# A change to a kernel

A Trainium2 kernel in Tile. Each change is traced through the code before it is run; then its result is given, and at the end why.

## The inputs

From the reference program:

~~~python
kernel_name = 'mk_recurrent_d1_jaxref_r4_bd9711'
_drawn_inputs = setup_inputs
def setup_inputs(seed: int=0):
    np.random.seed(seed)
    _w = jnp.asarray
    def _L0_attn_setup():
        import jax, jax.numpy as jnp
        import numpy as np
        BH = 32
        BW = 32
        key = jax.random.key(seed)
        k1, k2, k3, k4 = jax.random.split(key, 4)
        B, S, K, N = (2, 512, 1024, 1024)
        data = jax.random.normal(k1, (B, S, K), dtype=jnp.float32)
        weight = jax.random.normal(k2, (N, K), dtype=jnp.float32) * 0.02
        bias = jax.random.normal(k3, (N,), dtype=jnp.float32) * 0.02
        Nb, Kb = (N // BH, K // BW)
        block_on = jax.random.uniform(k4, (Nb, Kb)) < 0.3
        mask = jnp.repeat(jnp.repeat(block_on, BH, axis=0), BW, axis=1).astype(jnp.int32)
        return {'data': data, 'mask': mask, 'weight': weight, 'bias': bias}
    _L0_attn_in = _L0_attn_setup()
    def _L0_ffn_setup():
        import jax, jax.numpy as jnp
        import numpy as np
        import math
        B, S, IN, OUT = (4, 512, 1024, 1024)
        E, R, K = (8, 64, 128)
        SCALE = 64.0 / 64.0
        MULTIPLIER = 1.0
        key = jax.random.key(seed)
        ks = jax.random.split(key, 6)
        return {'x': jax.random.normal(ks[0], (B, S, IN), jnp.float32), 'W_org': jax.random.normal(ks[1], (OUT, IN), jnp.float32) * 0.02, 'lora_down': jax.random.normal(ks[2], (E, IN, R), jnp.float32) * 0.02, 'lora_up': jax.random.normal(ks[3], (E, R, OUT), jnp.float32) * 0.02, 'lora_keys': jax.random.normal(ks[4], (E, K), jnp.float32), 'Wq': jax.random.normal(ks[5], (K, IN), jnp.float32) * 0.02}
    _L0_ffn_in = _L0_ffn_setup()
    _d = {'L0_attn_data': _L0_attn_in['data'], 'L0_attn_mask': _L0_attn_in['mask'], 'L0_attn_weight': _L0_attn_in['weight'], 'L0_attn_bias': _L0_attn_in['bias'], 'L0_ffn_W_org': _L0_ffn_in['W_org'], 'L0_ffn_lora_down': _L0_ffn_in['lora_down'], 'L0_ffn_lora_up': _L0_ffn_in['lora_up'], 'L0_ffn_lora_keys': _L0_ffn_in['lora_keys'], 'L0_ffn_Wq': _L0_ffn_in['Wq']}
    _x0 = _d['L0_attn_data']
    _d['L0_attn_data'] = jax.random.normal(jax.random.fold_in(jax.random.key(seed), 1), (2, 1024, 1024), dtype=_x0.dtype)
    del _x0
    return _d
def setup_inputs(seed=0):
    import zlib
    import numpy as np
    out = dict(_drawn_inputs(seed))
    spreads = {}
    factors = {'L0_attn_bias': 8.0,
     'L0_ffn_lora_down': 8.0,
     'L0_ffn_lora_up': 8.0,
     'L0_ffn_lora_keys': 8.0,
     'L0_ffn_Wq': 8.0}
    for name, (base, spread) in spreads.items():
        noise = np.random.default_rng([zlib.crc32(name.encode()), seed]).standard_normal(out[name].shape)
        drawn = base * np.exp(spread * noise) if base else spread * noise
        out[name] = jnp.asarray(drawn.astype(out[name].dtype))
    for name, factor in factors.items():
        out[name] = (out[name] * factor).astype(out[name].dtype)
    return out
~~~

## The kernel

This version passes the check below.

~~~python
import math
from contextlib import ExitStack
import concourse.bass as bass
import concourse.tile as tile
from concourse import mybir
from concourse._compat import with_exitstack
from concourse.masks import make_identity
F32 = mybir.dt.float32
F32R = mybir.dt.float32r
BF16 = mybir.dt.bfloat16
I32 = mybir.dt.int32
AF = mybir.ActivationFunctionType
ALU = mybir.AluOpType
AX = mybir.AxisListType
P = 128
B = 2
S = 1024
D = 1024
NKT = D // P
NH = 512
NQ = 256
TPB = S // P
E_, R_, KQ = 8, 64, 128
EPS = 1e-5
@with_exitstack
def kernel_body(
    ctx: ExitStack,
    tc: tile.TileContext,
    x: bass.AP,
    xT: bass.AP,
    maskT: bass.AP,
    wT: bass.AP,
    bias: bass.AP,
    worgT: bass.AP,
    down: bass.AP,
    up: bass.AP,
    keysT: bass.AP,
    wqT: bass.AP,
    out: bass.AP,
):
    nc = tc.nc
    cpool = ctx.enter_context(tc.tile_pool(name="const", bufs=1))
    wpool = ctx.enter_context(tc.tile_pool(name="wslot", bufs=2))
    xpool = ctx.enter_context(tc.tile_pool(name="xg", bufs=2))
    cupool = ctx.enter_context(tc.tile_pool(name="cu", bufs=1))
    stash_p = ctx.enter_context(tc.tile_pool(name="stash", bufs=8))
    nat = ctx.enter_context(tc.tile_pool(name="nat", bufs=3))
    stage = ctx.enter_context(tc.tile_pool(name="stage", bufs=2))
    small = ctx.enter_context(tc.tile_pool(name="small", bufs=2))
    ps_acc = ctx.enter_context(tc.tile_pool(name="ps_acc", bufs=4, space=bass.MemoryType.PSUM))
    ps_w = ctx.enter_context(tc.tile_pool(name="ps_w", bufs=2, space=bass.MemoryType.PSUM))
    ps_s = ctx.enter_context(tc.tile_pool(name="ps_s", bufs=2, space=bass.MemoryType.PSUM))
    ident = cpool.tile([P, P], F32, name="ident")
    make_identity(nc, ident)
    ones_r = cpool.tile([P, P], F32R, name="ones_r")
    nc.vector.memset(ones_r.bitcast(F32), 1.0)
    inv_s = cpool.tile([P, 1], F32, name="inv_s")
    nc.vector.memset(inv_s, 1.0 / S)
    mhalf = cpool.tile([P, 1], F32, name="mhalf")
    nc.vector.memset(mhalf, -0.5)
    ebase = cpool.tile([P, E_], F32, name="ebase")
    nc.vector.memset(ebase, math.e)
    blockones = cpool.tile([P, P], F32, name="blockones")
    nc.vector.memset(blockones, 0.0)
    for k in range(4):
        nc.vector.memset(blockones[32 * k : 32 * (k + 1), 32 * k : 32 * (k + 1)], 1.0)
    keys_sb = cpool.tile([P, E_], F32, name="keys_sb")
    bias_bc = cpool.tile([P, D], F32, name="bias_bc")
    wq_sb = cpool.tile([P, NKT, P], F32, name="wq_sb")
    m_sb = cpool.tile([P, NKT, 32], F32, name="m_sb")
    rstd = cpool.tile([P, B * TPB], F32, name="rstd")
    acc = [cpool.tile([P, D], F32, name=f"acc{b}", tag="acc") for b in range(B)]
    xg = {}
    negm = {}
    def stats(t, xn):
        st = small.tile([P, 2, 6], F32, name="st", bufs=3)
        for h in range(2):
            nc.vector.bn_stats(st[:, h, :], xn[:, h * NH : (h + 1) * NH])
        mv = small.tile([P, 2], F32, name="mv", bufs=10)
        nc.vector.bn_aggr(mv, st)
        ve = small.tile([P, 1], F32, name="ve", bufs=3)
        nc.gpsimd.tensor_scalar(ve, mv[:, 1:2], EPS, None, ALU.add)
        r = rstd[:, t : t + 1]
        nc.gpsimd.tensor_tensor(r, ve, mhalf, ALU.pow)
        mr = small.tile([P, 1], F32, name="mr", bufs=3)
        nc.gpsimd.tensor_scalar(mr, mv[:, 0:1], r, -1.0, ALU.mult, ALU.mult)
        return mv[:, 0:1], mr
    def normed(b, i, src, dst):
        t = b * TPB + i
        mean, mr = stats(t, src)
        negm[t] = mean
        nc.scalar.activation(dst, src, AF.Identity, bias=mr, scale=rstd[:, t : t + 1])
    def nat_tile(b, i):
        t = b * TPB + i
        xn = nat.tile([P, D], F32, name="xnat", tag="nat")
        nc.sync.dma_start(xn, x[t * P : (t + 1) * P, :])
        if i == 0:
            normed(b, i, xn, acc[b])
        else:
            normed(b, i, xn, xn)
            nc.vector.tensor_tensor(acc[b], acc[b], xn, ALU.add)
    def group(b, g):
        if (b, g) not in xg:
            xg[(b, g)] = xpool.tile([P, NKT, 2, NH], F32R, name="xgrp", tag="xg")
        return xg[(b, g)]
    def tok_direct(b, i, xn):
        t = b * TPB + i
        nc.sync.dma_start(xn, x[t * P : (t + 1) * P, :])
        normed(b, i, xn, xn)
        g, j = divmod(i, 4)
        dst = group(b, g)
        cols = slice(j * P, (j + 1) * P)
        for h in range(2):
            pool, tag = ((ps_s, "ps_s"), (ps_w, "psw"))[h]
            pt = pool.tile([P, 4, P], F32, name="pt", tag=tag)
            for k in range(4):
                kt = 4 * h + k
                nc.tensor.transpose(pt[:, k, :], xn[:, kt * P : (kt + 1) * P], ident)
            hi = dst[:, 4 * h : 4 * h + 4, 0, cols]
            nc.scalar.copy(hi, pt)
            nc.vector.tensor_tensor(dst[:, 4 * h : 4 * h + 4, 1, cols], pt, hi.bitcast(F32), ALU.subtract)
    def turn_group(b, g, xs, sums):
        dst = group(b, g)
        for kt in range(NKT):
            pool, tag = ((ps_s, "ps_s"), (ps_w, "psw"))[kt % 2]
            pt = pool.tile([P, NH], F32, name="pt", tag=tag)
            for j in range(4):
                nc.tensor.transpose(pt[:, j * P : (j + 1) * P], xs[:, j, kt * P : (kt + 1) * P], ident)
            hi = dst[:, kt, 0, :]
            nc.scalar.activation(hi, pt, AF.Copy, accum_out=sums[:, kt : kt + 1])
            nc.vector.tensor_tensor(dst[:, kt, 1, :], pt, hi.bitcast(F32), ALU.subtract)
    mean_ps = {}
    def mean_row(b, g):
        mean_ps[(b, g)] = ps_s.tile([P, NH], F32, name="mean_ps", tag="ps_s")
    def mean_tile(b, i):
        t = b * TPB + i
        g, j = divmod(i, 4)
        dh = small.tile([P, P], F32R, name="dh")
        dl = small.tile([P, P], F32R, name="dl")
        nc.vector.tensor_scalar(dh, ident, negm[t], None, ALU.mult)
        nc.vector.scalar_tensor_tensor(
            dl, ident, negm[t], dh.bitcast(F32), ALU.mult, ALU.subtract
        )
        o = mean_ps[(b, g)][:, j * P : (j + 1) * P]
        nc.tensor.matmul(o, lhsT=ones_r, rhs=dh, start=True, stop=False)
        nc.tensor.matmul(o, lhsT=ones_r, rhs=dl, start=False, stop=True)
    def xprep(b, g, off, ntok):
        dst = group(b, g)
        nk = NH // ntok
        t0 = b * S + g * NH + off
        for k0 in range(0, NKT, nk):
            st = stage.tile([P, nk, ntok], F32, name="xt", tag="st", bufs=6)
            nc.sync.dma_start(
                st,
                xT[k0 * P : (k0 + nk) * P, t0 : t0 + ntok].rearrange(
                    "(k p) t -> p k t", p=P
                ),
            )
            mb = mean_ps[(b, g)][:, off : off + ntok].unsqueeze(1).to_broadcast([P, nk, ntok])
            nc.vector.tensor_tensor(st, st, mb, ALU.subtract)
            hi = dst[:, k0 : k0 + nk, 0, off : off + ntok]
            nc.scalar.copy(hi, st)
            nc.vector.tensor_tensor(
                dst[:, k0 : k0 + nk, 1, off : off + ntok], st, hi.bitcast(F32), ALU.subtract
            )
    def mask_quarter(qr, hold=None):
        s8 = small.tile([P, NKT, 8], F32, name="s8")
        for c in range(2):
            if hold is not None:
                mt = hold[:, 4 * c : 4 * c + 4, :]
            else:
                mt = nat.tile([P, 4, NQ], I32, name="mt", tag="nat")
            nc.sync.dma_start(
                mt,
                maskT[4 * c * P : 4 * (c + 1) * P, qr * NQ : (qr + 1) * NQ].rearrange("(k p) n -> p k n", p=P),
            )
            nc.vector.tensor_reduce(
                s8[:, 4 * c : 4 * c + 4, :], mt.rearrange("p k (b i) -> p k b i", i=32), AX.X, ALU.add
            )
        mp = ps_s.tile([P, NKT * 8], F32, name="mp", tag="ps_s")
        nc.tensor.matmul(mp, lhsT=blockones, rhs=s8.rearrange("p k b -> p (k b)"), start=True, stop=True)
        nc.vector.tensor_scalar(
            m_sb[:, :, 8 * qr : 8 * (qr + 1)], mp.rearrange("p (k b) -> p k b", b=8), 0.0, None, ALU.is_gt
        )
    def new_slot():
        return wpool.tile([P, NKT, 2, NH], F32R, name="slot", tag="w")
    def s_chunk(dst, h, kt):
        st = stage.tile([P, NH], F32, name="ws", tag="st", bufs=6)
        nc.sync.dma_start(st, wT[kt * P : (kt + 1) * P, h * NH : (h + 1) * NH])
        nc.vector.tensor_tensor(
            st.rearrange("p (b i) -> p b i", i=32),
            st.rearrange("p (b i) -> p b i", i=32),
            m_sb[:, kt, 16 * h : 16 * (h + 1)].unsqueeze(2).to_broadcast([P, 16, 32]),
            ALU.mult,
        )
        hi = dst[:, kt, 0, :]
        nc.scalar.copy(hi, st)
        nc.vector.tensor_tensor(dst[:, kt, 1, :], st, hi.bitcast(F32), ALU.subtract)
    def s_quarter(dst, qr, hold):
        c0 = qr * NQ
        cols = slice(c0 % NH, c0 % NH + NQ)
        for k0 in range(0, NKT, 4):
            nc.sync.dma_start(
                hold[:, k0 : k0 + 4, :],
                wT[k0 * P : (k0 + 4) * P, c0 : c0 + NQ].rearrange("(k p) n -> p k n", p=P),
            )
        for k0 in range(0, NKT, 2):
            st = hold[:, k0 : k0 + 2, :]
            for kt in range(k0, k0 + 2):
                v = hold[:, kt, :].rearrange("p (b i) -> p b i", i=32)
                nc.vector.tensor_tensor(
                    v, v, m_sb[:, kt, 8 * qr : 8 * (qr + 1)].unsqueeze(2).to_broadcast([P, 8, 32]), ALU.mult
                )
            hi = dst[:, k0 : k0 + 2, 0, cols]
            nc.scalar.copy(hi, st)
            nc.vector.tensor_tensor(dst[:, k0 : k0 + 2, 1, cols], st, hi.bitcast(F32), ALU.subtract)
    csel = {}
    def coeffs(b, sums=None):
        mp = ps_s.tile([P, NKT], F32, name="mxp", tag="ps_s")
        for kt in range(NKT):
            nc.tensor.matmul(
                mp[:, kt : kt + 1], lhsT=acc[b][:, kt * P : (kt + 1) * P], rhs=inv_s, start=True, stop=True
            )
        ms = small.tile([P, NKT], F32, name="ms")
        if sums is None:
            nc.vector.tensor_copy(ms, mp)
        else:
            nc.vector.scalar_tensor_tensor(ms, sums, 1.0 / S, mp, ALU.mult, ALU.add)
        qp = ps_s.tile([P, 1], F32, name="qp", tag="ps_s")
        for kt in range(NKT):
            nc.tensor.matmul(
                qp, lhsT=wq_sb[:, kt, :], rhs=ms[:, kt : kt + 1], start=kt == 0, stop=kt == NKT - 1
            )
        qb = small.tile([P, P], F32, name="qb", bufs=1)
        nc.vector.tensor_copy(qb, qp.to_broadcast([P, P]))
        sp = ps_s.tile([P, E_], F32, name="sp", tag="ps_s")
        nc.tensor.matmul(sp, lhsT=qb, rhs=keys_sb, start=True, stop=True)
        sc = small.tile([P, E_], F32, name="sc")
        nc.vector.tensor_scalar(sc, sp, 1.0 / math.sqrt(KQ), None, ALU.mult)
        mx = small.tile([P, 1], F32, name="mx")
        nc.vector.tensor_reduce(mx, sc, AX.X, ALU.max)
        nc.vector.tensor_scalar(sc, sc, mx, None, ALU.subtract)
        ex = small.tile([P, E_], F32, name="ex")
        nc.gpsimd.tensor_tensor(ex, ebase, sc, ALU.pow)
        sm = small.tile([P, 1], F32, name="sm")
        nc.vector.tensor_reduce(sm, ex, AX.X, ALU.add)
        rs = small.tile([P, 1], F32, name="rs")
        nc.vector.reciprocal(rs, sm)
        nc.vector.tensor_scalar(ex, ex, rs, None, ALU.mult)
        c = small.tile([P, 4], F32, name="c")
        e2 = ex.rearrange("p (j two) -> p two j", two=2)
        nc.vector.tensor_copy(c[0:64, :], e2[0:64, 0, :])
        nc.vector.tensor_copy(c[64:128, :], e2[64:128, 1, :])
        csel[b] = c
    cu = {}
    def scale_up(b, h):
        t = cupool.tile([P, 4, 2, NH], F32R, name="cut", tag="cu")
        for c in range(4):
            st = stage.tile([P, NH], F32, name="us", tag="st", bufs=6)
            nc.sync.dma_start(st, up[c * P : (c + 1) * P, h * NH : (h + 1) * NH])
            s = csel[b][:, c : c + 1]
            hi = t[:, c, 0, :]
            nc.scalar.activation(hi, st, AF.Copy, scale=s)
            nc.vector.scalar_tensor_tensor(
                t[:, c, 1, :], st, s, hi.bitcast(F32), ALU.mult, ALU.subtract
            )
        cu[(b, h)] = t
    def y_chunk(dst, b, h, kt):
        ds = stage.tile([P, 4, P], F32, name="ds", tag="st", bufs=6)
        nc.sync.dma_start(ds, down[kt])
        dhi = stage.tile([P, 4, P], F32R, name="dhi", bufs=2)
        dlo = stage.tile([P, 4, P], F32R, name="dlo", bufs=2)
        nc.scalar.copy(dhi, ds)
        nc.vector.tensor_tensor(dlo, ds, dhi.bitcast(F32), ALU.subtract)
        ws = stage.tile([P, NH], F32, name="wo", tag="st", bufs=6)
        nc.sync.dma_start(ws, worgT[kt * P : (kt + 1) * P, h * NH : (h + 1) * NH])
        u = cu[(b, h)]
        ps = ps_w.tile([P, NH], F32, name="psw", tag="psw")
        for c in range(4):
            nc.tensor.matmul(ps, lhsT=dhi[:, c, :], rhs=u[:, c, 0, :], start=c == 0, stop=False)
            nc.tensor.matmul(ps, lhsT=dhi[:, c, :], rhs=u[:, c, 1, :], start=False, stop=False)
            nc.tensor.matmul(ps, lhsT=dlo[:, c, :], rhs=u[:, c, 0, :], start=False, stop=c == 3)
        nc.vector.tensor_tensor(ws, ws, ps, ALU.add)
        hi = dst[:, kt, 0, :]
        nc.scalar.copy(hi, ws)
        nc.vector.tensor_tensor(dst[:, kt, 1, :], ws, hi.bitcast(F32), ALU.subtract)
    stash = {}
    def gemm(b, i, w, c0=0, n=NH):
        ps = ps_acc.tile([P, NH], F32, name="acc_ps", tag="acc_ps")[:, :n]
        g, j = divmod(i, 4)
        xs = xg[(b, g)]
        cols = slice(j * P, (j + 1) * P)
        wc = slice(c0, c0 + n)
        for kt in range(NKT):
            nc.tensor.matmul(ps, lhsT=xs[:, kt, 0, cols], rhs=w[:, kt, 0, wc], start=kt == 0, stop=False)
            nc.tensor.matmul(ps, lhsT=xs[:, kt, 0, cols], rhs=w[:, kt, 1, wc], start=False, stop=False)
            nc.tensor.matmul(ps, lhsT=xs[:, kt, 1, cols], rhs=w[:, kt, 0, wc], start=False, stop=kt == NKT - 1)
        return ps
    def s_evac(o, ps, b, i, c0, n):
        if b == 0:
            nc.vector.tensor_tensor(o, ps, bias_bc[:, c0 : c0 + n], ALU.add)
        else:
            t = b * TPB + i
            nc.vector.scalar_tensor_tensor(
                o, ps, rstd[:, t : t + 1], bias_bc[:, c0 : c0 + n], ALU.mult, ALU.add
            )
    def y_evac(o, ps, b, i):
        t = b * TPB + i
        nc.scalar.activation(o, ps, AF.Silu, scale=1.0 if b == 0 else rstd[:, t : t + 1])
    def quarter_tile(b, h, i, w, qr):
        if qr == 0:
            stash[(b, h, i)] = stash_p.tile([P, NH], F32, name="stash", tag="stash")
        c0 = qr * NQ
        s_evac(stash[(b, h, i)][:, c0 : c0 + NQ], gemm(b, i, w, c0, NQ), b, i, h * NH + c0, NQ)
    def phase_tile(kind, b, h, i, w, final):
        t = b * TPB + i
        if final:
            res = stage.tile([P, NH], F32, name="res", tag="res", bufs=2)
            nc.sync.dma_start(res, x[t * P : (t + 1) * P, h * NH : (h + 1) * NH])
        ps = gemm(b, i, w)
        if final:
            mine = stage.tile([P, NH], F32, name="mine", tag="g", bufs=2)
        else:
            mine = stash_p.tile([P, NH], F32, name="stash", tag="stash")
        if kind == "s":
            s_evac(mine, ps, b, i, h * NH, NH)
        else:
            y_evac(mine, ps, b, i)
        if not final:
            stash[(b, h, i)] = mine
            return
        nc.vector.tensor_tensor(mine, mine, stash[(b, h, i)], ALU.mult)
        nc.vector.tensor_tensor(res, res, mine, ALU.add)
        nc.sync.dma_start(out[t * P : (t + 1) * P, h * NH : (h + 1) * NH], res)
    def phase(kind, b, h, w, final, before):
        for i in range(TPB):
            for job in before.get(i, []):
                job()
            phase_tile(kind, b, h, i, w, final)
    J = lambda f, *a: (lambda: f(*a))
    s0 = new_slot()
    ramp = wpool.tile([P, 4, 2, D], F32, name="ramp", tag="w")
    mh = [ramp[:, q, :, :].rearrange("p a (k n) -> p (a k) n", n=NQ).bitcast(I32) for q in range(2)]
    wh = [ramp[:, 2 + q, :, :].rearrange("p a (k n) -> p (a k) n", n=NQ) for q in range(2)]
    xlate = cupool.tile([P, 4, D], F32, name="xlate", tag="cu")
    xearly = [acc[0]] + [None] * 3
    sums = small.tile([P, NKT], F32, name="sums", bufs=1)
    def early(i):
        if i > 0:
            xearly[i] = nat.tile([P, D], F32, name="xnat", tag="nat")
        tok_direct(0, i, xearly[i])
    early(0)
    mask_quarter(0, mh[0])
    s_quarter(s0, 0, wh[0])
    early(1)
    nc.sync.dma_start(bias_bc, bias.partition_broadcast(P))
    quarter_tile(0, 0, 0, s0, 0)
    early(2)
    early(3)
    quarter_tile(0, 0, 1, s0, 0)
    mask_quarter(1, mh[1])
    s_quarter(s0, 1, wh[1])
    quarter_tile(0, 0, 2, s0, 0)
    quarter_tile(0, 0, 3, s0, 0)
    for j in range(4):
        nc.sync.dma_start(xlate[:, j, :], x[(4 + j) * P : (5 + j) * P, :])
        normed(0, 4 + j, xlate[:, j, :], xlate[:, j, :])
        quarter_tile(0, 0, j, s0, 1)
    nc.sync.dma_start(wq_sb, wqT.rearrange("(k p) q -> p k q", p=P))
    nc.sync.dma_start(keys_sb, keysT)
    turn_group(0, 1, xlate, sums)
    for i in range(1, 4):
        nc.vector.tensor_tensor(acc[0], acc[0], xearly[i], ALU.add)
    y00 = new_slot()
    coeffs(0, sums)
    scale_up(0, 0)
    for i in range(4, TPB):
        phase_tile("s", 0, 0, i, s0, False)
        y_chunk(y00, 0, 0, 2 * i - 8)
        y_chunk(y00, 0, 0, 2 * i - 7)
    y01 = new_slot()
    jobs = {i: [J(y_chunk, y01, 0, 1, i)] for i in range(TPB)}
    jobs[0].insert(0, J(scale_up, 0, 1))
    jobs[1].append(J(mask_quarter, 2))
    jobs[3].append(J(mask_quarter, 3))
    phase("y", 0, 0, y00, True, jobs)
    s1 = new_slot()
    jobs = {i: [J(s_chunk, s1, 1, i), J(nat_tile, 1, i)] for i in range(TPB)}
    phase("y", 0, 1, y01, False, jobs)
    y11 = new_slot()
    jobs = {i: [J(y_chunk, y11, 1, 1, i)] for i in range(TPB)}
    jobs[0] = [J(coeffs, 1), J(scale_up, 1, 1)] + jobs[0]
    def means(b, g):
        mean_row(b, g)
        for j in range(4):
            mean_tile(b, 4 * g + j)
    jobs[4] += [J(means, 1, 0), J(xprep, 1, 0, 0, NH)]
    phase("s", 0, 1, s1, True, jobs)
    jobs = {0: [J(means, 1, 1), J(xprep, 1, 1, 0, NH)]}
    phase("s", 1, 1, s1, False, jobs)
    y10 = new_slot()
    jobs = {i: [J(y_chunk, y10, 1, 0, i)] for i in range(TPB)}
    jobs[0].insert(0, J(scale_up, 1, 0))
    phase("y", 1, 1, y11, True, jobs)
    s0 = new_slot()
    jobs = {i: [J(s_chunk, s0, 0, i)] for i in range(TPB)}
    phase("y", 1, 0, y10, False, jobs)
    phase("s", 1, 0, s0, True, {})
_ORDER = ["x", "xT", "maskT", "wT", "bias", "worgT", "down", "up", "keysT", "wqT"]
def _layout(inputs):
    import numpy as np
    a = {k: np.asarray(v) for k, v in inputs.items()}
    x = a["L0_attn_data"].reshape(B * S, D)
    down = (
        a["L0_ffn_lora_down"].transpose(0, 2, 1).reshape(4, P, NKT, P).transpose(2, 1, 0, 3)
    )
    return {
        "x": x,
        "xT": x.T,
        "maskT": a["L0_attn_mask"].T,
        "wT": a["L0_attn_weight"].T,
        "bias": a["L0_attn_bias"],
        "worgT": a["L0_ffn_W_org"].T,
        "down": down,
        "up": a["L0_ffn_lora_up"].reshape(E_ * R_, D),
        "keysT": a["L0_ffn_lora_keys"].T,
        "wqT": a["L0_ffn_Wq"].T,
    }
def kernel(**inputs):
    import numpy as np
    import concourse.bacc as bacc
    from concourse.bass_utils import run_bass_kernel_spmd
    nc = bacc.Bacc("TRN2", target_bir_lowering=False, num_devices=1, dynamic_dma_scratch_size=SCRATCH)
    arrays, args = {}, []
    laid = _layout(inputs)
    for name in _ORDER:
        v = np.ascontiguousarray(laid[name])
        arrays[f"in_{name}_dram"] = v
        args.append(
            nc.dram_tensor(f"in_{name}_dram", v.shape, mybir.dt.from_np(v.dtype), kind="ExternalInput").ap()
        )
    args.append(nc.dram_tensor("out_0_dram", (B * S, D), F32, kind="ExternalOutput").ap())
    with tile.TileContext(nc, schedule_with_timeline_sim=True) as tc:
        kernel_body(tc, *args)
    r = run_bass_kernel_spmd(nc, [arrays], core_ids=[0])
    return r.results[0]["out_0_dram"].reshape(B, S, D)
SCRATCH = 1024
~~~

## The check

Each version is built for the chip and then run in the instruction-level simulator with its race detector on. The run must end, and the outputs must be finite and agree with the reference within bounds. A version can fail by a data race, a semaphore race, a deadlock, NaN or inf, wrong values, a read of memory that it has not written, or a refusal by the build. The simulator fills memory that was never written with NaN and refuses most reads of bytes that still belong to an earlier tile. Tile gives a tile its slot at its first write; tiles of one tag take their slots in the order in which the code first writes them, while other ready work may be reordered; a deadlock over slots is found when the kernel is built.

## Change 1, to the kernel above

~~~diff
--- before.py
+++ after.py
@@ -28,7 +28,7 @@
     tc: tile.TileContext,
     x: bass.AP,
     xT: bass.AP,
-    maskT: bass.AP,
+    mask: bass.AP,
     wT: bass.AP,
     bias: bass.AP,
     worgT: bass.AP,
@@ -60,10 +60,19 @@
     nc.vector.memset(mhalf, -0.5)
     ebase = cpool.tile([P, E_], F32, name="ebase")
     nc.vector.memset(ebase, math.e)
-    blockones = cpool.tile([P, P], F32, name="blockones")
-    nc.vector.memset(blockones, 0.0)
-    for k in range(4):
-        nc.vector.memset(blockones[32 * k : 32 * (k + 1), 32 * k : 32 * (k + 1)], 1.0)
+    expand = cpool.tile([P, NKT * P], BF16, name="expand")
+    nc.vector.memset(expand, 1.0)
+    ex4 = expand.rearrange("p (kb i) -> p kb i", i=32)
+    nc.gpsimd.affine_select(
+        out=ex4, in_=ex4, compare_op=ALU.is_ge, fill=0.0, base=0,
+        pattern=[[-4, 32], [0, 32]], channel_multiplier=1,
+    )
+    nc.gpsimd.affine_select(
+        out=ex4, in_=ex4, compare_op=ALU.is_ge, fill=0.0, base=3,
+        pattern=[[4, 32], [0, 32]], channel_multiplier=-1,
+    )
+    pick4 = cpool.tile([P, 4], F32, name="pick4")
+    nc.vector.tensor_reduce(pick4, ident.rearrange("p (a j) -> p j a", j=4), AX.X, ALU.add)
     keys_sb = cpool.tile([P, E_], F32, name="keys_sb")
     bias_bc = cpool.tile([P, D], F32, name="bias_bc")
     wq_sb = cpool.tile([P, NKT, P], F32, name="wq_sb")
@@ -105,7 +114,8 @@
         return xg[(b, g)]
     def tok_direct(b, i, xn):
         t = b * TPB + i
-        nc.sync.dma_start(xn, x[t * P : (t + 1) * P, :])
+        for h in range(2):
+            nc.sync.dma_start(xn[:, h * NH : (h + 1) * NH], x[t * P : (t + 1) * P, h * NH : (h + 1) * NH])
         normed(b, i, xn, xn)
         g, j = divmod(i, 4)
         dst = group(b, g)
@@ -164,24 +174,27 @@
                 dst[:, k0 : k0 + nk, 1, off : off + ntok], st, hi.bitcast(F32), ALU.subtract
             )
     def mask_quarter(qr, hold=None):
-        s8 = small.tile([P, NKT, 8], F32, name="s8")
+        s2 = small.tile([P, 2], F32, name="s2")
         for c in range(2):
-            if hold is not None:
-                mt = hold[:, 4 * c : 4 * c + 4, :]
-            else:
-                mt = nat.tile([P, 4, NQ], I32, name="mt", tag="nat")
-            nc.sync.dma_start(
-                mt,
-                maskT[4 * c * P : 4 * (c + 1) * P, qr * NQ : (qr + 1) * NQ].rearrange("(k p) n -> p k n", p=P),
-            )
-            nc.vector.tensor_reduce(
-                s8[:, 4 * c : 4 * c + 4, :], mt.rearrange("p k (b i) -> p k b i", i=32), AX.X, ALU.add
-            )
-        mp = ps_s.tile([P, NKT * 8], F32, name="mp", tag="ps_s")
-        nc.tensor.matmul(mp, lhsT=blockones, rhs=s8.rearrange("p k b -> p (k b)"), start=True, stop=True)
-        nc.vector.tensor_scalar(
-            m_sb[:, :, 8 * qr : 8 * (qr + 1)], mp.rearrange("p (k b) -> p k b", b=8), 0.0, None, ALU.is_gt
+            mt = hold[:, c, :] if hold is not None else nat.tile([P, D], I32, name="mt", tag="nat")
+            nc.sync.dma_start(mt, mask[2 * qr + c])
+            nc.scalar.activation(mt.bitcast(F32), mt, AF.Copy, accum_out=s2[:, c : c + 1])
+        on = small.tile([P, 2], F32, name="on")
+        nc.vector.tensor_scalar(on, s2, 0.0, None, ALU.is_gt)
+        r4 = small.tile([P, 2, 4], BF16, name="r4")
+        nc.vector.tensor_tensor(
+            r4,
+            on.unsqueeze(2).to_broadcast([P, 2, 4]),
+            pick4.unsqueeze(1).to_broadcast([P, 2, 4]),
+            ALU.mult,
         )
+        mp = ps_s.tile([P, NKT, 8], F32, name="mp", tag="ps_s")
+        for kt in range(NKT):
+            nc.tensor.matmul(
+                mp[:, kt, :], lhsT=expand[:, kt * P : (kt + 1) * P],
+                rhs=r4.rearrange("p a b -> p (a b)"), start=True, stop=True,
+            )
+        nc.vector.tensor_copy(m_sb[:, :, 8 * qr : 8 * (qr + 1)], mp)
     def new_slot():
         return wpool.tile([P, NKT, 2, NH], F32R, name="slot", tag="w")
     def s_chunk(dst, h, kt):
@@ -208,7 +221,8 @@
             st = hold[:, k0 : k0 + 2, :]
             for kt in range(k0, k0 + 2):
                 v = hold[:, kt, :].rearrange("p (b i) -> p b i", i=32)
-                nc.vector.tensor_tensor(
+                eng = nc.gpsimd if qr == 1 or kt % 2 else nc.vector
+                eng.tensor_tensor(
                     v, v, m_sb[:, kt, 8 * qr : 8 * (qr + 1)].unsqueeze(2).to_broadcast([P, 8, 32]), ALU.mult
                 )
             hi = dst[:, k0 : k0 + 2, 0, cols]
@@ -340,7 +354,7 @@
     J = lambda f, *a: (lambda: f(*a))
     s0 = new_slot()
     ramp = wpool.tile([P, 4, 2, D], F32, name="ramp", tag="w")
-    mh = [ramp[:, q, :, :].rearrange("p a (k n) -> p (a k) n", n=NQ).bitcast(I32) for q in range(2)]
+    mh = [ramp[:, q, :, :].bitcast(I32) for q in range(2)]
     wh = [ramp[:, 2 + q, :, :].rearrange("p a (k n) -> p (a k) n", n=NQ) for q in range(2)]
     xlate = cupool.tile([P, 4, D], F32, name="xlate", tag="cu")
     xearly = [acc[0]] + [None] * 3
@@ -353,10 +367,10 @@
     mask_quarter(0, mh[0])
     s_quarter(s0, 0, wh[0])
     early(1)
-    nc.sync.dma_start(bias_bc, bias.partition_broadcast(P))
     quarter_tile(0, 0, 0, s0, 0)
     early(2)
     early(3)
+    nc.sync.dma_start(bias_bc, bias.partition_broadcast(P))
     quarter_tile(0, 0, 1, s0, 0)
     mask_quarter(1, mh[1])
     s_quarter(s0, 1, wh[1])
@@ -406,18 +420,19 @@
     jobs = {i: [J(s_chunk, s0, 0, i)] for i in range(TPB)}
     phase("y", 1, 0, y10, False, jobs)
     phase("s", 1, 0, s0, True, {})
-_ORDER = ["x", "xT", "maskT", "wT", "bias", "worgT", "down", "up", "keysT", "wqT"]
+_ORDER = ["x", "xT", "mask", "wT", "bias", "worgT", "down", "up", "keysT", "wqT"]
 def _layout(inputs):
     import numpy as np
     a = {k: np.asarray(v) for k, v in inputs.items()}
     x = a["L0_attn_data"].reshape(B * S, D)
+    mask = a["L0_attn_mask"].reshape(8, 4, 32, 32, 32).transpose(0, 3, 1, 2, 4).reshape(8, P, D)
     down = (
         a["L0_ffn_lora_down"].transpose(0, 2, 1).reshape(4, P, NKT, P).transpose(2, 1, 0, 3)
     )
     return {
         "x": x,
         "xT": x.T,
-        "maskT": a["L0_attn_mask"].T,
+        "mask": mask,
         "wT": a["L0_attn_weight"].T,
         "bias": a["L0_attn_bias"],
         "worgT": a["L0_ffn_W_org"].T,
~~~

### Trace

1. The hunks, in order.
 - Argument `maskT` becomes `mask`.
 - `blockones` (F32 [128,128]) is replaced by `expand` (BF16 [128,1024]) with two `affine_select`, and `pick4` (F32 [128,4]) is added.
 - `tok_direct`: one load of `xn` becomes two half loads.
 - `mask_quarter`: loads `mask[2*qr+c]`, sums it on ScalarE into `s2`, then `on`, `r4`, eight matmuls into `mp` (tag `ps_s`) and a copy into `m_sb`.
 - `s_quarter`: some masking multiplies move to `nc.gpsimd`.
 - `mh` keeps shape [P,2,D].
 - The `bias_bc` load moves from before `quarter_tile(0, 0, 0, s0, 0)` to after `early(3)`.
 - `_ORDER` and `_layout`: new mask layout.

2. Argument order. `_ORDER` has `mask` third and the signature has `mask` third, so the binding is right. `_layout` gives shape (8,128,1024), and `mask[2 * qr + c]` with qr 0..3 and c 0..1 reaches 0..7. In bounds.

3. Mask layout. `reshape(8, 4, 32, 32, 32)` has axes (oct, j, r, kb, i). `transpose(0, 3, 1, 2, 4)` gives (oct, kb, j, r, i), so partition p = 4*kb + j and the row holds the 1024 entries of block (4*oct + j, kb). A full-row sum above zero means the block is on. The largest sum is 1024, exact in fp32.

4. `expand`. The first select keeps p - 4*kb >= 0 and the second keeps 3 + 4*kb - p >= 0. For kb=0 partitions 0..3 stay, for kb=17 partitions 68..71, for kb=31 partitions 124..127. The pattern [32],[32] covers all 1024 columns and the memset writes them first. The operand is in SBUF, legal for GpSimd.

5. `pick4`. `ident.rearrange("p (a j) -> p j a", j=4)` summed over a gives 1 where p % 4 == j. `make_identity(nc, ident)` stands earlier, so its bytes are written. Output F32.

6. `r4[p,a,b] = on[p,a] * pick4[p,b]`, values 0 or 1, exact in BF16. Matmul kt uses `expand` columns kt*128..+127; output partition 32*q+i sums p in 4*(4kt+q)..+3, which leaves `on[4*kb+b, a]` at column 4a+b. That column is N block 8*qr + 4*a + b, the one that `m_sb[:, :, 8 * qr : 8 * (qr + 1)]` needs. For kt=7, q=3, kb=31: partitions 124..127. Correct. Both matmul operands are BF16.

7. Does a later `start=True` in the same bank of `mp` damage an earlier column? The Trainium skill (PSUM page) says `first_mm` clears the bits and not the data over the bank. Each of the eight groups is one matmul on 8 disjoint columns, 64 fp32 in all, so nothing accumulates afterwards. Closed. `tensor_copy` reads `mp` by VectorE, legal.

8. `nc.scalar.activation(mt.bitcast(F32), mt, AF.Copy, accum_out=...)` writes over its own int32 input element by element, 4 bytes on 4 bytes at identical addresses. The float view is the same tile, and the later DMA into a `nat` slot waits on it. Both columns of `s2` are written before `on` reads them. `hold[:, c, :]` is [P,1024], equal to the DMA source.

9. `tok_direct` halves cover columns 0..511 and 512..1023; `normed` reads both after both. In `s_quarter`, `eng` is GpSimd for odd kt or qr=1; `v` and `m_sb` are in SBUF. The copy to `hi` reads two kt rows from two engines, and each is tracked by its tile access. Closed.

10. SBUF bytes per partition. wslot 2*32768 = 65536; xg 65536; cu 16384; stash 16384; nat 12288; stage 12288+4096+4096+4096+4096 = 28672: subtotal 204800. const: 512+512+2048+4096+4096+1024+4096 = 16384, plus about 224 for the narrow tiles. small: about 3936, narrow tiles rounded up to 32. Sum about 225344. The 224 KiB are 229376; less `SCRATCH` 1024 is 228352. About 3008 bytes remain, so it fits.

11. The moved load: who writes `bias_bc` before its first read? The new order is:
 `early(1)`
 `quarter_tile(0, 0, 0, s0, 0)`
 `early(2)`
 `early(3)`
 `nc.sync.dma_start(bias_bc, bias.partition_broadcast(P))`
 `quarter_tile(0, 0, 1, s0, 0)`.
 The first `quarter_tile` has b=0, i=0, qr=0, c0=0. It calls `s_evac(stash[...][:, 0:256], gemm(...), 0, 0, 0, 256)`.

12. In `s_evac` the branch `if b == 0:` executes `nc.vector.tensor_tensor(o, ps, bias_bc[:, c0 : c0 + n], ALU.add)`, which reads `bias_bc[:, 0:256]`. Does any earlier line write that tile? It is only declared by `cpool.tile([P, D], F32, name="bias_bc")`; no memset touches it, and the sole DMA into it now stands later.

13. Can reordering rescue it? Dependencies follow trace order: the read comes first and the DMA is a write after it, so the DMA must wait for the read. No edge makes the read wait for the DMA. In the earlier code the DMA stood before this call and gave the read its producer. The read is therefore without a producer on every schedule, and the tile has not even had its first write, which is what gives it a slot.

14. What the read meets: 256 fp32 columns on 128 partitions that were never written, NaN-filled in the simulator. If the values went on, `stash[(0,0,0)]` would carry NaN into `mine` and `out` rows 0..127, columns 0..255. The read itself comes before any such output. The later calls, `quarter_tile(0, 0, 1, s0, 0)` onward, follow the DMA and are fine.

15. Weighing. The new mask path, the matmul packing, the engine move and the space sum close. The moved bias load does not: step 12's read precedes the only write, certain on every schedule. The forecast is a read of never-written memory, with NaN in the output as its consequence if it were let through.

Verdict before the run: it reads memory that it has not written, or goes out of bounds (chance of passing: 2 in 100).

### Result

The version read memory that it had not written, or went out of bounds.

~~~text
RuntimeError: Attempt to read data for sbuf tensor bias_bc_108 (id: 14) accessed memory that's uninitialized
~~~

## Trying a fix

Steps 12 and 13 found it: the message's `bias_bc_108` is the tile `bias_bc`, read uninitialized by `s_evac` in `quarter_tile(0, 0, 0, s0, 0)` ahead of its only DMA. A repair must trace that DMA before this call; its former place does so.

~~~diff
--- before.py
+++ after.py
@@ -368,8 +368,8 @@
     s_quarter(s0, 0, wh[0])
     early(1)
+    nc.sync.dma_start(bias_bc, bias.partition_broadcast(P))
     quarter_tile(0, 0, 0, s0, 0)
     early(2)
     early(3)
-    nc.sync.dma_start(bias_bc, bias.partition_broadcast(P))
     quarter_tile(0, 0, 1, s0, 0)
     mask_quarter(1, mh[1])
~~~

The DMA now precedes every `s_evac` and gives the first read its producer. It fills all 1024 columns, and no tile or byte is added. What remains open is a fault that the stopped run hid, such as the second mask quarter's multiplies on `nc.gpsimd` or the later `nat` mask tiles. The trace's layout and matmul arithmetic holds, and the build had already been accepted, so a pass is likely. Chance of passing: 91 in 100.

The patched version passed the check.

The run confirms that a producer traced before the first reader is enough; it was the simulator's check, and the patched version was not run on a chip. The patch cures the fault and gives up only the later place of the bias load. Moving `quarter_tile(0, 0, 0, s0, 0)` below that load would also put the write before the read and keep the load behind `early(3)`; no run tested that.

## Why change 1 failed

The deciding rule comes from the code's order and the check's description: a read traced before the only write has no producer. Before the change, the place of the DMA above the first `quarter_tile` call protected that read. On a chip (not run) the add would take whatever bytes SBUF held, so the first 256 output columns of token tile 0 would be unreliable.

The trace in hindsight. Steps 11 to 13 decided it. Step 1 has one false phrase, "`mh` keeps shape [P,2,D]": each old `mh` entry was rearranged to [128, 8, 256], and only the new one is [128, 2, 1024]. It does not touch the finding. The words "from two engines" in step 9 hold for qr=0 only: at qr=1 GpSimd multiplies both rows, which does not touch the finding either. The terms of step 10 add up to its 225344, leaving 3008 under 228352. The failing version was built and reached a read, which bears out that it fits. The patched version keeps the mask path, the `expand` matmuls and the GpSimd multiplies and passes, so the check raises nothing against them together; none was tested alone.

To carry over. When the first write of a tile's bytes, such as the load of a constant, is moved later in Tile code, list every call between its old and new place and follow each into its helpers, for the branch taken at those arguments, to see whether one reads those bytes before that write.
